# A change to a kernel

A Trainium2 kernel in Tile for eight cores. Each change is traced through the code before it is run; then its result is given, and at the end why.

## The inputs

From the reference program:

~~~python
kernel_name = 'mk_hybrid_d1_jaxref_r8_5f1b7d'
~~~

The reference program's inputs, by name, type and shape, before any split over the cores:

~~~text
L0_attn_a_x: bfloat16 [8, 512, 128]
L0_attn_a_w_qkv: bfloat16 [128, 384]
L0_attn_a_b_qkv: bfloat16 [384]
L0_attn_a_w_out: bfloat16 [128, 128]
L0_attn_a_b_out: bfloat16 [128]
L0_attn_a_ln_g: bfloat16 [128]
L0_attn_a_ln_b: bfloat16 [128]
L0_attn_b_Wq: bfloat16 [128, 128]
L0_attn_b_Wk: bfloat16 [128, 128]
L0_attn_b_Wv: bfloat16 [128, 128]
L0_attn_b_Wo: bfloat16 [128, 128]
L0_ffn_Wr: bfloat16 [8, 128]
L0_ffn_br: bfloat16 [8]
L0_ffn_W1: bfloat16 [8, 512, 128]
L0_ffn_b1: bfloat16 [8, 512]
L0_ffn_W2: bfloat16 [8, 128, 512]
L0_ffn_b2: bfloat16 [8, 128]
L0_ffn_ln_w: bfloat16 [128]
L0_ffn_ln_b: bfloat16 [128]
~~~

## The kernel

This version passes the check below.

~~~python
import numpy as np
import ml_dtypes
import concourse.bass as bass
import concourse.tile as tile
from concourse import mybir
F = mybir.dt.float32
B = mybir.dt.bfloat16
R = mybir.dt.float32r
ACT = mybir.ActivationFunctionType
ALU = mybir.AluOpType
AX = mybir.AxisListType
def input_shard_spec():
    return {"L0_attn_a_x": (("core_a", "core_b", "hbm"), None, None)}
def _consts():
    ident = np.eye(128, dtype=np.float32)
    cent = ident - 1.0 / 128.0
    blk = np.full((128, 128), -1e30, np.float32)
    for h in range(16):
        blk[8 * h:8 * h + 8, 8 * h:8 * h + 8] = 0.0
    caus = np.where(np.arange(128)[:, None] > np.arange(128)[None, :], -1e30, 0.0).astype(np.float32)
    fold = ident.copy()
    fold[:, 127] = -1.0
    fold[127, :] = 0.0
    rows = np.zeros((128, 3), np.float32)
    r = np.arange(128) % 32
    rows[:, 0] = (r == 24)
    rows[:, 1] = np.where((r >= 16) & (r < 24), -1.0, np.where(r == 24, 1.0, 0.0))
    rows[:, 2] = np.where((r >= 8) & (r < 16), -1.0, 0.0)
    return np.concatenate([ident, fold.T, caus, cent, blk, fold, rows, -ident[:, 0:8]], axis=1).astype(ml_dtypes.bfloat16)
def kernel(tc, ins, outs):
    nc = tc.nc
    V, A, G, T, S = nc.vector, nc.scalar, nc.gpsimd, nc.tensor, nc.sync
    I = {k[3:]: v for k, v in ins.items()}
    cb_d = nc.inline_tensor(_consts(), name="cb_np")
    with tc.sbuf_pool(name="per", bufs=1) as P, tc.sbuf_pool(name="wk", bufs=2) as W, \
            tc.psum_pool(name="big", bufs=2) as PB, tc.psum_pool(name="ac", bufs=1) as PA, tc.psum_pool(name="sm", bufs=1) as PS, \
            tc.psum_pool(name="half", bufs=2) as PY:
        def per(name, shape, dt):
            return P.tile(shape, dt, name=name)
        def view(t, shape):
            n = int(np.prod(shape[1:]))
            v = t[0:shape[0], 0:n]
            if len(shape) == 3:
                v = v.rearrange("p (a b) -> p a b", b=shape[2])
            return v
        def sm(shape, dt=F):
            return view(PS.tile([128, 512 if dt == F else 1024], dt, name="sm", tag="sm"), shape)
        def acc(shape):
            return view(PA.tile([128, 512], F, name="acc", tag="acc"), shape)
        def big(shape):
            return view(PB.tile([128, 1024], F, name="big", tag="big"), shape)
        def half(shape):
            return view(PY.tile([128, 512], F, name="half", tag="half"), shape)
        x = per("x", [128, 4, 128], B)
        cb = per("cb", [128, 779], B)
        wqkv = per("wqkv", [128, 384], B)
        gb = per("gb", [128, 2], B)
        brow = per("brow", [1, 512], B)
        wout = per("wout", [128, 128], B)
        w1n = per("w1n", [128, 32, 128], B)
        w1t = per("w1t", [128, 32, 128], B)
        w2t = per("w2t", [128, 4, 8, 128], B)
        wrn = per("wrn", [8, 128], B)
        brr = per("brr", [128, 8], B)
        b2p = per("b2p", [128, 128], B)
        lnwb = per("lnwb", [128, 2, 128], B)
        bw = per("bw", [128, 4, 128], B)
        row = lambda ap: ap.rearrange("(a d) -> a d", a=1)
        col = lambda ap: ap.rearrange("(p a) -> p a", a=1)
        zb = per("zb", [128, 512], B)
        G.memset(zb[:], 0.0)
        G.memset(brr[:], 0.0)
        G.memset(b2p[:], 0.0)
        S.dma_start(out=x[:], in_=I["attn_a_x"][0].rearrange("(h p b) d -> p h b d", p=128, b=2))
        A.dma_start(out=cb[:], in_=cb_d[:, :])
        A.dma_start(out=wqkv[:], in_=I["attn_a_w_qkv"][:, :])
        S.dma_start(out=gb[:, 0:1], in_=col(I["attn_a_ln_g"]))
        S.dma_start(out=gb[:, 1:2], in_=col(I["attn_a_ln_b"]))
        S.dma_start(out=brow[:, 0:384], in_=row(I["attn_a_b_qkv"]))
        S.dma_start(out=wout[:], in_=I["attn_a_w_out"][:, :])
        S.dma_start(out=brow[:, 384:512], in_=row(I["attn_a_b_out"]))
        S.dma_start_transpose(out=w1n[:].rearrange("p a b -> p (a b)"), in_=I["ffn_W1"].rearrange("e f d -> (e f) d"))
        S.dma_start(out=w1t[127:128, :, :], in_=I["ffn_b1"].rearrange("e (c p) -> (e c) p", p=128).unsqueeze(0))
        S.dma_start(out=wrn[:], in_=I["ffn_Wr"][:, :])
        S.dma_start(out=brr[127:128, :], in_=row(I["ffn_br"]))
        S.dma_start_transpose(out=w2t[:].rearrange("p c e h -> p c (e h)"), in_=I["ffn_W2"].rearrange("e h f -> (e h) f"))
        S.dma_start(out=b2p[0:8, :], in_=I["ffn_b2"][:, :])
        S.dma_start(out=lnwb[:, 0, :], in_=row(I["ffn_ln_w"]).broadcast_to([128, 128]))
        S.dma_start(out=lnwb[:, 1, :], in_=row(I["ffn_ln_b"]).broadcast_to([128, 128]))
        for i, n in enumerate(("Wq", "Wk", "Wv", "Wo")):
            S.dma_start(out=bw[:, i, :], in_=I["attn_b_" + n][:, :])
        identb, unfoldb, causb = cb[:, 0:128], cb[:, 128:256], cb[:, 256:384]
        centb, blkb, foldb = cb[:, 384:512], cb[:, 512:640], cb[:, 640:768]
        ident = per("ident", [128, 128], F)
        foldr = per("foldr", [128, 128], R)
        rows = per("rows", [128, 3], F)
        ones_row = per("ones_row", [1, 128], B)
        mhalf = per("mhalf", [128, 8], F)
        dum = per("dum", [128, 8], F)
        cwpad = per("cwpad", [128, 4, 128], B)
        vx = per("vx", [128, 4, 16, 9], B)
        wqP = per("wqP", [128, 512], R)
        wkP = per("wkP", [128, 512], R)
        wvt = per("wvt", [128, 128], R)
        wot = per("wot", [128, 128], B)
        wrt = per("wrt", [128, 8], R)
        xhb = [per("xhb%d" % h, [128, 256], B) for h in range(2)]
        xhr = [per("xhr%d" % h, [128, 256], R) for h in range(2)]
        xaT = per("xaT", [128, 512], R)
        kp = per("kp", [128, 4, 512], B)
        qs = per("qs", [128, 4, 512], B)
        x1 = per("x1", [128, 4, 128], F)
        x2 = [per("x2%d" % h, [128, 2, 128], F) for h in range(2)]
        x3 = [per("x3%d" % h, [128, 2, 128], F) for h in range(2)]
        x4 = [per("x4%d" % h, [128, 2, 128], B) for h in range(2)]
        every = [per("every%d" % h, [128, 8, 256], B) for h in range(2)]
        E = mybir.EngineType
        def rsqrt(out, in_):
            G.tensor_tensor(out=out, in0=in_, in1=mhalf[:, 0:in_.shape[1]], op=ALU.pow)
        class Stats:
            def __init__(self, blocks, eps, nm):
                n = len(blocks)
                st = W.tile([128, n, 6], F, name="st_" + nm, tag="st")
                self.ag = ag = W.tile([128, n, 2], F, name="ag_" + nm, tag="ag")
                ve = W.tile([128, n], F, name="ve_" + nm, tag="ve")
                self.rs = W.tile([128, n], F, name="rs_" + nm, tag="rs")
                for i, b in enumerate(blocks):
                    V.bn_stats(out=st[:, i, :], in_=b)
                for i in range(n):
                    V.bn_aggr(out=ag[:, i, :], in_=st[:, i, :])
                V.tensor_scalar(out=ve[:], in0=ag[:, :, 1], scalar1=eps, scalar2=None, op0=ALU.add)
                rsqrt(self.rs[:], ve[:])
        class Norm:
            def __init__(self, nm, xs):
                self.nm, self.xs = nm, xs
            def a(self):
                self.s = Stats([self.xs[:, b, :] for b in range(2)], 1e-5, self.nm)
            def b(self, eng=V):
                self.xh = W.tile([128, 2, 128], F, name="xh_" + self.nm, tag="xh")
                for b in range(2):
                    eng.tensor_scalar(out=self.xh[:, b, :], in0=self.xs[:, b, :], scalar1=self.s.ag[:, b, 0:1], scalar2=self.s.rs[:, b:b + 1],
                                    op0=ALU.subtract, op1=ALU.mult)
            def c(self):
                self.xp = sm([128, 256])
                for b in range(2):
                    T.transpose(self.xp[:, 128 * b:128 * b + 128], self.xh[:, b, :], ident[:])
        with tc.manual_schedule(engines={E.PE, E.Activation, E.DVE, E.Pool}):
            V.memset(mhalf[:], -0.5)
            V.memset(ones_row[:], 1.0)
            A.activation(dum[:], mhalf[:], ACT.Exp)
            for h in range(2):
                V.tensor_scalar(out=xhr[h][96:128, :], in0=zb[96:128, 0:256], scalar1=1.0, scalar2=None, op0=ALU.add)
                G.memset(xhb[h][96:128, :], 1.0)
            G.memset(cwpad[:], 0.0)
            wu = big([128, 1024])
            for k in range(8):
                T.matmul(wu[:, 512 * (k % 2):512 * (k % 2) + 512], lhsT=zb[:, 0:128], rhs=zb[:], start=True, stop=True)
            st = per("st_x", [128, 4, 6], F)
            ag = per("ag_x", [128, 4, 2], F)
            for b in range(4):
                V.bn_stats(out=st[:, b, :], in_=x[:, b, :])
            for b in range(4):
                V.bn_aggr(out=ag[:, b, :], in_=st[:, b, :])
            v2 = per("v2", [128, 8], F)
            V.tensor_scalar(out=v2[:, 0:4], in0=ag[:, :, 1], scalar1=1.0 + 1e-5, scalar2=1e-10, op0=ALU.mult, op1=ALU.add)
            r2 = per("r2", [128, 8], F)
            rsqrt(r2[:, 0:4], v2[:, 0:4])
            V.tensor_scalar(out=v2[:, 4:8], in0=ag[:, :, 1], scalar1=1e-5, scalar2=None, op0=ALU.add)
            rsqrt(r2[:, 4:8], v2[:, 4:8])
            xTp = sm([128, 512], B)
            for b in range(4):
                T.transpose(xTp[:, 128 * b:128 * b + 128], x[:, b, :], identb)
            xT = per("xT", [128, 512], B)
            gf = per("gf", [128, 2], F)
            V.tensor_copy(gf[:], gb[:])
            gc = per("gc", [128, 128], F)
            V.tensor_scalar(out=gc[:], in0=centb, scalar1=gf[:, 0:1], scalar2=None, op0=ALU.mult)
            wf = per("wf", [128, 384], F)
            A.copy(wf[:], wqkv[:])
            kvp = big([128, 2, 512])
            T.matmul(kvp[:, 0, 0:256], lhsT=gc[:], rhs=wf[:, 128:384], start=True, stop=True)
            cbp = kvp[:, 1, 0:256]
            T.matmul(cbp, lhsT=gb[:, 1:2].broadcast_to([128, 128]), rhs=wqkv[:, 128:384], start=True, stop=False)
            T.matmul(cbp, lhsT=ones_row[:], rhs=brow[:, 128:384], start=False, stop=True)
            A.copy(xT[:], xTp)
            wkv = per("wkv", [128, 2, 256], B)
            A.copy(wkv[:, 0, :], kvp[:, 0, 0:256])
            V.tensor_tensor(out=wkv[:, 1, :], in0=kvp[:, 0, 0:256], in1=wkv[:, 0, :], op=ALU.subtract)
            ckv = per("ckv", [128, 256], F)
            A.copy(ckv[:], cbp)
            aqp = sm([128, 129])
            T.matmul(aqp[:, 0:128], lhsT=wf[:, 0:128], rhs=gc[:], start=True, stop=True)
            T.matmul(aqp[:, 128:129], lhsT=wqkv[:, 0:128], rhs=gb[:, 1:2], start=True, stop=False)
            T.matmul(aqp[:, 128:129], lhsT=brow[:, 0:128], rhs=ones_row[:, 0:1], start=False, stop=True)
            aq = per("aq", [128, 130], F)
            A.copy(aq[:, 0:129], aqp)
            woutf = per("woutf", [128, 128], F)
            A.copy(woutf[:], wout[:])
            V.tensor_copy(ident[:], identb)
            kv = per("kv", [128, 4, 256], F)
            kvb = big([128, 4, 256])
            for k in range(2):
                for b in range(4):
                    T.matmul(kvb[:, b, :], lhsT=xT[:, 128 * b:128 * b + 128], rhs=wkv[:, k, :], start=k == 0 and b % 2 == 0, stop=k == 1, skip_group_check=True)
            for b in range(4):
                V.scalar_tensor_tensor(out=kv[:, b, :], in0=kvb[:, b, :], scalar=r2[:, b:b + 1], in1=ckv[:], op0=ALU.mult, op1=ALU.add)
            ktv = acc([128, 128])
            for b in range(4):
                T.matmul(ktv, lhsT=kv[:, b, 0:128], rhs=kv[:, b, 128:256], start=b == 0, stop=b == 3)
            def w1_prep(q):
                wp = big([128, 8, 128])
                for k in range(2):
                    T.matmul(wp[:, 4 * k:4 * k + 4, :], lhsT=unfoldb, rhs=w1n[:, 8 * q + 4 * k:8 * q + 4 * k + 4, :], start=True, stop=True)
                A.copy(w1t[0:127, 8 * q:8 * q + 8, :], wp[0:127])
            w1_prep(0)
            w1_prep(1)
            sk = per("sk", [128, 128], F)
            V.tensor_tensor(out=sk[:], in0=ktv, in1=blkb, op=ALU.add)
            nmx = per("nmx", [128, 3], F)
            V.tensor_reduce(out=nmx[:, 0:1], in_=sk[:], axis=AX.X, op=ALU.max, negate=True)
            xx = per("xx", [128, 4, 128], F)
            for b in range(2):
                V.tensor_scalar(out=xx[:, b, :], in0=x[:, b, :], scalar1=ag[:, b, 0:1], scalar2=r2[:, 4 + b:5 + b], op0=ALU.subtract, op1=ALU.mult)
            G.tensor_tensor(out=xx[:, 0:2], in0=xx[:, 0:2], in1=x[:, 0:2], op=ALU.add)
            A.activation(sk[:], sk[:], ACT.Exp, bias=nmx[:, 0:1], accum_out=nmx[:, 1:2])
            V.reciprocal(nmx[:, 2:3], nmx[:, 1:2])
            V.tensor_scalar(out=sk[:], in0=sk[:], scalar1=nmx[:, 2:3], scalar2=None, op0=ALU.mult)
            w1_prep(2)
            atp = sm([128, 129])
            T.matmul(atp, lhsT=sk[:], rhs=aq[:, 0:129], start=True, stop=True)
            for b in range(2, 4):
                V.tensor_scalar(out=xx[:, b, :], in0=x[:, b, :], scalar1=ag[:, b, 0:1], scalar2=r2[:, 4 + b:5 + b], op0=ALU.subtract, op1=ALU.mult)
            G.tensor_tensor(out=xx[:, 2:4], in0=xx[:, 2:4], in1=x[:, 2:4], op=ALU.add)
            at = per("at", [128, 129], F)
            V.tensor_copy(at[:], atp)
            mcp = big([128, 2, 512])
            mp, cyp = mcp[:, 0, 0:128], mcp[:, 1, 0:128]
            T.matmul(mp, lhsT=at[:, 0:128], rhs=woutf[:], start=True, stop=True)
            T.matmul(cyp, lhsT=at[:, 128:129].broadcast_to([128, 128]), rhs=woutf[:], start=True, stop=False)
            T.matmul(cyp, lhsT=ones_row[:], rhs=brow[:, 384:512], start=False, stop=True)
            mh = per("mh", [128, 2, 128], B)
            A.copy(mh[:, 0, :], mp)
            V.tensor_tensor(out=mh[:, 1, :], in0=mp, in1=mh[:, 0, :], op=ALU.subtract)
            cy = per("cy", [128, 128], F)
            A.copy(cy[:], cyp)
            ypp = sm([128, 4, 128])
            for b in range(4):
                for k in range(2):
                    T.matmul(ypp[:, b, :], lhsT=xT[:, 128 * b:128 * b + 128], rhs=mh[:, k, :], start=k == 0, stop=k == 1)
            wrp = acc([128, 8])
            T.matmul(wrp, lhsT=wrn[:], rhs=identb[0:8, 0:8], start=True, stop=False)
            T.matmul(wrp, lhsT=wrn[:, 127:128].broadcast_to([8, 128]), rhs=cb[0:8, 771:779], start=False, stop=False)
            T.matmul(wrp, lhsT=identb, rhs=brr[:], start=False, stop=True)
            w1_prep(3)
            hv = lambda t, h: t[:, 2 * h:2 * h + 2, :]
            cyb = cy[:].unsqueeze(1).broadcast_to([128, 2, 128])
            G.tensor_tensor(out=xx[:, 0:2], in0=xx[:, 0:2], in1=cyb, op=ALU.add)
            V.tensor_tensor(out=xx[:, 2:4], in0=xx[:, 2:4], in1=cyb, op=ALU.add)
            class FFN:
                def __init__(f, nm, hf, xs):
                    f.nm, f.hf, f.xs = nm, hf, xs
                    f.n = Norm(nm, xs)
                def evac_b(f, on_act=False):
                    (A.copy if on_act else V.tensor_copy)(xhb[f.hf][0:127, :], f.n.xp[0:127, :])
                def evac_r(f, on_act=False):
                    (A.copy if on_act else V.tensor_copy)(xhr[f.hf][0:127, :], f.n.xp[0:127, :])
                def router_a(f):
                    f.xb = W.tile([128, 2, 128], F, name="xb_" + f.nm, tag="xb")
                    G.tensor_tensor(out=f.xb[:], in0=f.xs, in1=lnwb[:, 1, :].unsqueeze(1).broadcast_to([128, 2, 128]), op=ALU.add)
                    f.lgp = sm([128, 2, 8])
                    for b in range(2):
                        T.matmul(f.lgp[:, b, :], lhsT=xhr[f.hf][:, 128 * b:128 * b + 128], rhs=wrt[:], start=True, stop=True)
                def router_b(f):
                    f.lg = W.tile([128, 2, 8], F, name="lg_" + f.nm, tag="lg")
                    f.mx = W.tile([128, 2, 8], F, name="mx_" + f.nm, tag="mx")
                    f.dd = W.tile([128, 3, 2], F, name="dd_" + f.nm, tag="dd")
                    f.cwa = W.tile([128, 2, 2, 8], F, name="cwa_" + f.nm, tag="cwa")
                    V.tensor_copy(f.lg[:], f.lgp)
                    for b in range(2):
                        V.max(out=f.mx[:, b, :], in_=f.lg[:, b, :])
                    V.tensor_tensor(out=f.dd[:, 0, :], in0=f.mx[:, :, 0], in1=f.mx[:, :, 1], op=ALU.subtract)
                    for k in range(2):
                        V.tensor_tensor(out=f.cwa[:, k], in0=f.lg[:], in1=f.mx[:, :, k:k + 1].broadcast_to([128, 2, 8]), op=ALU.is_ge)
                def router_c(f):
                    A.activation(f.dd[:, 1, :], f.dd[:, 0, :], ACT.Tanh, scale=0.5)
                    V.tensor_scalar(out=f.dd[:, 2, :], in0=f.dd[:, 1, :], scalar1=-0.5, scalar2=0.5, op0=ALU.mult, op1=ALU.add)
                    f.cw = W.tile([128, 2, 8], F, name="cw_" + f.nm, tag="cw")
                    for k in range(2):
                        V.tensor_tensor(out=f.cwa[:, k], in0=f.cwa[:, k], in1=f.dd[:, 1 + k, :].unsqueeze(2).broadcast_to([128, 2, 8]), op=ALU.mult)
                    V.tensor_tensor(out=f.cw[:], in0=f.cwa[:, 0], in1=f.cwa[:, 1], op=ALU.add)
                    V.tensor_copy(cwpad[:, 2 * f.hf:2 * f.hf + 2, 0:8], f.cw[:])
                def router_d(f):
                    ctp = sm([128, 256], B)
                    for b in range(2):
                        T.transpose(ctp[:, 128 * b:128 * b + 128], cwpad[:, 2 * f.hf + b, :], identb)
                    f.ct = W.tile([128, 256], B, name="ct_" + f.nm, tag="ct")
                    V.tensor_copy(f.ct[:], ctp)
                def zinit(f):
                    f.z = acc([128, 256])
                    for b in range(2):
                        o = f.z[:, 128 * b:128 * b + 128]
                        T.matmul(o, lhsT=xhr[f.hf][:, 128 * b:128 * b + 128], rhs=foldr[:], start=b == 0, stop=False, skip_group_check=True)
                        T.matmul(o, lhsT=f.ct[:, 128 * b:128 * b + 128], rhs=b2p[:], start=False, stop=False, skip_group_check=True)
                def up(f, e):
                    h = big([128, 4, 256])
                    for c in range(4):
                        T.matmul(h[:, c, :], lhsT=w1t[:, 4 * e + c, :], rhs=xhb[f.hf][:], start=True, stop=True)
                    g = W.tile([128, 4, 256], B, name="g", tag="g", bufs=3)
                    A.activation(g[:], h, ACT.Gelu)
                    return g
                def down(f, e, g):
                    y = half([128, 2, 128])
                    for b in range(2):
                        for c in range(4):
                            T.matmul(y[:, b, :], lhsT=g[:, c, 128 * b:128 * b + 128], rhs=w2t[:, c, e, :], start=c == 0, stop=c == 3)
                    ym = W.tile([128, 2, 128], B, name="ym", tag="ym", bufs=6)
                    V.tensor_tensor(out=ym[:], in0=y, in1=f.cw[:, :, e:e + 1].broadcast_to([128, 2, 128]), op=ALU.mult)
                    def zacc():
                        T.matmul(f.z, lhsT=identb, rhs=ym[:].rearrange("p a b -> p (a b)"), start=False, stop=e == 7, skip_group_check=True)
                    return zacc
                def tail_a(f):
                    f.tail_s()
                    f.tail_z()
                def tail_s(f):
                    f.s = Stats([f.z[:, 128 * b:128 * b + 128] for b in range(2)], 1e-12, f.nm + "z")
                def tail_z(f):
                    f.zt = W.tile([128, 2, 128], F, name="zt_" + f.nm, tag="zt")
                    for b in range(2):
                        V.scalar_tensor_tensor(out=f.zt[:, b, :], in0=f.z[:, 128 * b:128 * b + 128], scalar=f.s.ag[:, b, 0:1], in1=lnwb[:, 0, :],
                                               op0=ALU.subtract, op1=ALU.mult)
                def tail_b(f, xo):
                    for b in range(2):
                        V.scalar_tensor_tensor(out=xo[:, b, :], in0=f.zt[:, b, :], scalar=f.s.rs[:, b:b + 1], in1=f.xb[:, b, :], op0=ALU.mult, op1=ALU.add)
            def ffn_pair(fs, first, hooks):
                us = [(f, e) for f in fs for e in range(8)]
                gs, pend = {}, []
                def up(i):
                    if i < 16:
                        f, e = us[i]
                        gs[i] = f.up(e)
                up(0)
                for st in first:
                    st()
                up(1)
                for i, (f, e) in enumerate(us):
                    z = f.down(e, gs.pop(i))
                    if e == 4:
                        f.zinit()
                    if e == 0 or e >= 4:
                        for p in pend:
                            p()
                        pend = []
                    pend.append(z)
                    up(i + 2)
                    for st in hooks.get(i, ()):
                        st()
                for p in pend:
                    p()
            class Prep(Norm):
                def __init__(self, hf, xs):
                    super().__init__("b%d" % hf, xs)
                    self.hf = hf
                    self.hs = slice(256 * hf, 256 * hf + 256)
                def d(self):
                    V.tensor_copy(xaT[:, self.hs].rearrange("d (p b) -> d b p", b=2), self.xp.rearrange("d (b p) -> d b p", b=2))
                def strips(self, is_k, g0, gn, ps, on_act):
                    w, dst, c = (wkP, kp, 1) if is_k else (wqP, qs, 2)
                    pp = ps([128, gn, 256])
                    for k in range(gn):
                        T.matmul(pp[:, k, :], lhsT=w[:, 128 * (g0 + k):128 * (g0 + k) + 128], rhs=xaT[:, self.hs], start=True, stop=True)
                    hi = W.tile([128, 4, 256], B, name="hi", tag="hi", bufs=3)
                    (A.copy if on_act else V.tensor_copy)(hi[:, 0:gn], pp)
                    V.scalar_tensor_tensor(out=dst[:, g0:g0 + gn, self.hs], in0=hi[:, 0:gn], scalar=rows[:, c:c + 1], in1=pp, op0=ALU.mult, op1=ALU.add)
                def vals(self):
                    vp = sm([128, 2, 128])
                    for b in range(2):
                        blk = 2 * self.hf + b
                        T.matmul(vp[:, b, :], lhsT=xaT[:, 128 * blk:128 * blk + 128], rhs=wvt[:], start=True, stop=True)
                    for b in range(2):
                        A.copy(vx[:, 2 * self.hf + b, :, 0:8], vp[:, b, :].rearrange("p (h r) -> p h r", r=8))
            nu = [0]
            class Attn:
                def __init__(self, hf):
                    self.hf = hf
                def start(self):
                    self.pvt = acc([128, 288])
                    T.matmul(self.pvt, lhsT=zb[:, 0:128], rhs=zb[:, 0:288], start=True, stop=False, skip_group_check=True)
                def unit(self, blk, i):
                    nj = blk + 1
                    n = 128 * nj
                    gn = (4, 2, 1, 1)[blk]
                    g0, s0 = gn * (i // 2), 2 * (i % 2)
                    b = blk % 2
                    qb = slice(128 * blk, 128 * blk + 128)
                    nu[0] += 1
                    joint = nu[0] % 3 != 0
                    if joint:
                        t = PB.tile([128, 2, 512], F, name="big", tag="big")[:, :, 0:gn * n].rearrange("p s (g k) -> p s g k", g=gn)
                        o = [t[:, 0], t[:, 1]]
                    else:
                        o = [half([128, gn, n]), half([128, gn, n])]
                    for u in range(2):
                        T.matmul(o[u][:, :, 128 * blk:n], lhsT=causb, rhs=identb.unsqueeze(1).broadcast_to([128, gn, 128]), start=True, stop=False, skip_group_check=True)
                    for k in range(gn):
                        for u in range(2):
                            s = s0 + u
                            T.matmul(o[u][:, k, :], lhsT=qs[32 * s:32 * s + 24, g0 + k, qb], rhs=kp[32 * s:32 * s + 24, g0 + k, 0:n],
                                     start=False, stop=k == gn - 1, skip_group_check=True)
                    mn = W.tile([128, 2, 4], F, name="mn", tag="mn", bufs=6)
                    if joint:
                        V.tensor_reduce(out=mn[:, :, 0:gn], in_=t, axis=AX.X, op=ALU.max, negate=True)
                    else:
                        for u in range(2):
                            V.tensor_reduce(out=mn[:, u, 0:gn], in_=o[u], axis=AX.X, op=ALU.max, negate=True)
                    pt = W.tile([128, 1024], B, name="pt", tag="pt", bufs=6)
                    ptT = W.tile([128, 8, 128], B, name="ptT", tag="ptT", bufs=7)
                    pv = pt[:, 0:2 * gn * n].rearrange("p (s g k) -> p s g k", s=2, g=gn)
                    for u in range(2):
                        for k in range(gn):
                            A.activation(pv[:, u, k, :], o[u][:, k, :], ACT.Exp, bias=mn[:, u, k:k + 1])
                    S.dma_start_transpose(out=ptT[:, 0:2 * gn * nj, :], in_=pt[:, 0:2 * gn * n])
                    def prod():
                        for u in range(2):
                            for k in range(gn):
                                hh = 4 * (g0 + k) + s0 + u
                                for j in range(nj):
                                    T.matmul(self.pvt[:, 144 * b + 9 * hh:144 * b + 9 * hh + 9], lhsT=ptT[:, (u * gn + k) * nj + j, :], rhs=vx[:, j, hh, :],
                                             start=False, stop=False, skip_group_check=True)
                    return prod
                def e1(self):
                    pv3 = self.pvt.rearrange("p (h r) -> p h r", r=9)
                    rc = W.tile([128, 32], F, name="rc", tag="rc")
                    V.reciprocal(rc[:], pv3[:, :, 8])
                    self.ob = W.tile([128, 2, 128], B, name="ob", tag="ob")
                    V.tensor_tensor(out=self.ob[:].rearrange("p a (h r) -> p (a h) r", r=8), in0=pv3[:, :, 0:8], in1=rc[:].unsqueeze(2).broadcast_to([128, 32, 8]), op=ALU.mult)
                def e2(self):
                    self.otp = sm([128, 256], B)
                    for b in range(2):
                        T.transpose(self.otp[:, 128 * b:128 * b + 128], self.ob[:, b, :], identb)
                def e3(self):
                    self.ot = W.tile([128, 256], B, name="ot", tag="ot")
                    V.tensor_copy(self.ot[:], self.otp)
                def e4(self):
                    ov = self.ot[:].rearrange("d (p b) -> d b p", b=2)
                    self.yp = sm([128, 2, 128])
                    for b in range(2):
                        T.matmul(self.yp[:, b, :], lhsT=ov[:, b, :], rhs=wot[:], start=True, stop=True)
                def e5(self):
                    V.tensor_tensor(out=x3[self.hf][:], in0=self.yp, in1=x2[self.hf][:], op=ALU.add)
            def fill(n):
                o = sm([128, 512])
                for k in range(n):
                    T.matmul(o, lhsT=identb, rhs=w1n[:, 0:4, :], start=True, stop=True)
            def attn_w_prep():
                bwp = sm([128, 512], B)
                for i in range(4):
                    T.transpose(bwp[:, 128 * i:128 * i + 128], bw[:, i, :], identb)
                for w, c, k in ((wqP, 0, float(8 ** -0.5)), (wkP, 128, 1.0)):
                    V.tensor_scalar(out=w[:].rearrange("p (h t r) -> p h t r", t=4, r=8)[:, :, 0:3, :],
                                    in0=bwp[:, c:c + 128].rearrange("p (h r) -> p h r", r=8).unsqueeze(2).broadcast_to([128, 16, 3, 8]),
                                    scalar1=k, scalar2=None, op0=ALU.mult)
                V.tensor_copy(wvt[:], bwp[:, 256:384])
                V.tensor_copy(wot[:], bwp[:, 384:512])
            def send(h):
                with tc.collective(replica_groups=[list(range(8))], shared_outs=[every[h][:]], sems=1) as cc:
                    (recv,) = cc.sems
                    cc.remote_dma_broadcast_einops(every[h][:], x4[h][:].rearrange("p a b -> p (a b)"), remote_sem=recv, repeat="R p f -> S p R f")
                    cc.wait_inc(recv, 16, acquire=[every[h][:]])
                S.dma_start(out=outs[0].rearrange("r (h p b) d -> h p r (b d)", p=128, b=2)[h], in_=every[h][:])
            f0, f1 = FFN("f0", 0, hv(x1, 0)), FFN("f1", 1, hv(x1, 1))
            for b in range(2):
                V.scalar_tensor_tensor(out=x1[:, b, :], in0=ypp[:, b, :], scalar=r2[:, b:b + 1], in1=xx[:, b, :], op0=ALU.mult, op1=ALU.add)
            f0.n.a()
            for b in range(2, 4):
                V.scalar_tensor_tensor(out=x1[:, b, :], in0=ypp[:, b, :], scalar=r2[:, b:b + 1], in1=xx[:, b, :], op0=ALU.mult, op1=ALU.add)
            V.tensor_copy(wrt[:], wrp)
            f0.n.b()
            f1.n.a()
            f0.n.c()
            f0.evac_b(True)
            f0.evac_r(True)
            V.tensor_copy(foldr[:], foldb)
            f1.n.b()
            def consts():
                V.tensor_scalar(out=wqP[:], in0=zb[:], scalar1=1.0, scalar2=None, op0=ALU.mult)
                V.tensor_scalar(out=wkP[:], in0=zb[:], scalar1=1.0, scalar2=None, op0=ALU.mult)
                V.tensor_copy(rows[:], cb[:, 768:771])
                V.memset(vx[:], 1.0)
            p0, p1 = Prep(0, x2[0]), Prep(1, x2[1])
            ffn_pair([f0, f1], [f0.router_a, f0.router_b, f0.router_c], {
                0: [f1.n.c, f1.evac_b, lambda: f1.evac_r(True)],
                1: [f0.router_d],
                2: [f1.router_a, f1.router_b],
                3: [f1.router_c],
                4: [consts],
                5: [f1.router_d],
                6: [attn_w_prep],
                8: [f0.tail_a],
                9: [lambda: f0.tail_b(x2[0]), p0.a],
                10: [p0.b],
                11: [p0.c, p0.d],
                12: [lambda: p0.strips(True, 0, 2, sm, False)],
                13: [lambda: p0.strips(False, 0, 2, half, True)],
                14: [lambda: p0.strips(True, 2, 2, sm, False)],
                15: [lambda: p0.strips(False, 2, 2, half, True)],
            })
            a0, a1 = Attn(0), Attn(1)
            g0, g1 = FFN("g0", 0, x3[0][:]), FFN("g1", 1, x3[1][:])
            prods = []
            def U(blk, i):
                prods.append((a0 if blk < 2 else a1).unit(blk, i))
                if len(prods) > 5:
                    prods.pop(0)()
            def pop(n):
                for _ in range(min(n, len(prods))):
                    prods.pop(0)()
            def flush():
                while prods:
                    prods.pop(0)()
            f1.tail_a()
            p0.vals()
            U(0, 0)
            f1.tail_b(x2[1])
            p1.a()
            U(0, 1)
            a0.start()
            p1.b()
            U(1, 0)
            p1.c()
            p1.d()
            U(1, 1)
            p1.strips(True, 0, 4, big, True)
            U(1, 2)
            p1.strips(False, 0, 4, big, True)
            U(1, 3)
            p1.vals()
            U(2, 0)
            U(2, 1)
            U(2, 2)
            U(2, 3)
            U(2, 4)
            a0.e1()
            a1.start()
            U(2, 5)
            a0.e2()
            a0.e3()
            U(2, 6)
            a0.e4()
            a0.e5()
            U(2, 7)
            g0.n.a()
            U(3, 0)
            g0.n.b()
            U(3, 1)
            g0.n.c()
            U(3, 2)
            g0.evac_b()
            g0.evac_r()
            U(3, 3)
            g0.router_a()
            U(3, 4)
            g0.router_b()
            for i in range(5, 8):
                U(3, i)
            g0.router_c()
            fill(6)
            ffn_pair([g0, g1], [], {
                0: [lambda: pop(3)],
                1: [flush, a1.e1, g0.router_d],
                2: [a1.e2, a1.e3],
                3: [a1.e4, a1.e5, g1.n.a],
                4: [g1.n.b],
                5: [g1.n.c, g1.evac_b, lambda: g1.evac_r(True)],
                6: [g1.router_a, g1.router_b],
                7: [g1.router_c],
                9: [g0.tail_s, g1.router_d],
                10: [g0.tail_z],
                11: [lambda: g0.tail_b(x4[0][:]), lambda: send(0)],
            })
            g1.tail_a()
            g1.tail_b(x4[1][:])
            send(1)
~~~

## The check

Each version is built for the chip and then run in the instruction-level simulator with its race detector on. The run must end, and the outputs must be finite and agree with the reference within bounds. A version can fail by a data race, a semaphore race, a deadlock, NaN or inf, wrong values, a read of memory that it has not written, or a refusal by the build. The simulator fills memory that was never written with NaN and refuses most reads of bytes that still belong to an earlier tile. Tile gives a tile its slot at its first write; tiles of one tag take their slots in the order in which the code first writes them, while other ready work may be reordered; a deadlock over slots is found when the kernel is built.

## Change 1, to the kernel above

~~~diff
--- before.py
+++ after.py
@@ -331,7 +331,7 @@
                 def tail_b(f, xo):
                     for b in range(2):
                         V.scalar_tensor_tensor(out=xo[:, b, :], in0=f.zt[:, b, :], scalar=f.s.rs[:, b:b + 1], in1=f.xb[:, b, :], op0=ALU.mult, op1=ALU.add)
-            def ffn_pair(fs, first, hooks):
+            def ffn_pair(fs, first, hooks, warm=0):
                 us = [(f, e) for f in fs for e in range(8)]
                 gs, pend = {}, []
                 def up(i):
@@ -342,6 +342,8 @@
                 for st in first:
                     st()
                 up(1)
+                if warm:
+                    fill(warm)
                 for i, (f, e) in enumerate(us):
                     z = f.down(e, gs.pop(i))
                     if e == 4:
@@ -412,6 +414,15 @@
                     else:
                         for u in range(2):
                             V.tensor_reduce(out=mn[:, u, 0:gn], in_=o[u], axis=AX.X, op=ALU.max, negate=True)
+                    def soft():
+                        self.soft(blk, i, o, mn)
+                    return soft
+                def soft(self, blk, i, o, mn):
+                    nj = blk + 1
+                    n = 128 * nj
+                    gn = (4, 2, 1, 1)[blk]
+                    g0, s0 = gn * (i // 2), 2 * (i % 2)
+                    b = blk % 2
                     pt = W.tile([128, 1024], B, name="pt", tag="pt", bufs=6)
                     ptT = W.tile([128, 8, 128], B, name="ptT", tag="ptT", bufs=7)
                     pv = pt[:, 0:2 * gn * n].rearrange("p (s g k) -> p s g k", s=2, g=gn)
@@ -426,7 +437,7 @@
                                 for j in range(nj):
                                     T.matmul(self.pvt[:, 144 * b + 9 * hh:144 * b + 9 * hh + 9], lhsT=ptT[:, (u * gn + k) * nj + j, :], rhs=vx[:, j, hh, :],
                                              start=False, stop=False, skip_group_check=True)
-                    return prod
+                    prods.append(prod)
                 def e1(self):
                     pv3 = self.pvt.rearrange("p (h r) -> p h r", r=9)
                     rc = W.tile([128, 32], F, name="rc", tag="rc")
@@ -447,8 +458,8 @@
                         T.matmul(self.yp[:, b, :], lhsT=ov[:, b, :], rhs=wot[:], start=True, stop=True)
                 def e5(self):
                     V.tensor_tensor(out=x3[self.hf][:], in0=self.yp, in1=x2[self.hf][:], op=ALU.add)
-            def fill(n):
-                o = sm([128, 512])
+            def fill(n, ps=sm):
+                o = ps([128, 512])
                 for k in range(n):
                     T.matmul(o, lhsT=identb, rhs=w1n[:, 0:4, :], start=True, stop=True)
             def attn_w_prep():
@@ -476,6 +487,7 @@
             V.tensor_copy(wrt[:], wrp)
             f0.n.b()
             f1.n.a()
+            fill(4, half)
             f0.n.c()
             f0.evac_b(True)
             f0.evac_r(True)
@@ -500,16 +512,18 @@
                 10: [p0.b],
                 11: [p0.c, p0.d],
                 12: [lambda: p0.strips(True, 0, 2, sm, False)],
-                13: [lambda: p0.strips(False, 0, 2, half, True)],
-                14: [lambda: p0.strips(True, 2, 2, sm, False)],
-                15: [lambda: p0.strips(False, 2, 2, half, True)],
-            })
+                14: [lambda: p0.strips(False, 0, 2, sm, False)],
+            }, 2)
             a0, a1 = Attn(0), Attn(1)
             g0, g1 = FFN("g0", 0, x3[0][:]), FFN("g1", 1, x3[1][:])
-            prods = []
-            def U(blk, i):
-                prods.append((a0 if blk < 2 else a1).unit(blk, i))
-                if len(prods) > 5:
+            prods, softs = [], []
+            def U(blk, i, *misc):
+                softs.append((a0 if blk < 2 else a1).unit(blk, i))
+                for m in misc:
+                    m()
+                if len(softs) > 1:
+                    softs.pop(0)()
+                if len(prods) > 4:
                     prods.pop(0)()
             def pop(n):
                 for _ in range(min(n, len(prods))):
@@ -517,51 +531,30 @@
             def flush():
                 while prods:
                     prods.pop(0)()
-            f1.tail_a()
-            p0.vals()
-            U(0, 0)
-            f1.tail_b(x2[1])
-            p1.a()
-            U(0, 1)
-            a0.start()
-            p1.b()
-            U(1, 0)
-            p1.c()
-            p1.d()
-            U(1, 1)
-            p1.strips(True, 0, 4, big, True)
-            U(1, 2)
-            p1.strips(False, 0, 4, big, True)
-            U(1, 3)
-            p1.vals()
-            U(2, 0)
-            U(2, 1)
-            U(2, 2)
-            U(2, 3)
+            st = lambda p, k, g: (lambda: p.strips(k, g, 2, sm, True))
+            U(1, 0, f1.tail_a, a0.start)
+            U(1, 1, st(p0, True, 2), lambda: f1.tail_b(x2[1]))
+            U(1, 2, st(p0, False, 2), p1.a)
+            U(1, 3, p0.vals, p1.b)
+            U(0, 0, p1.c, p1.d)
+            U(0, 1, st(p1, True, 0))
+            U(2, 0, st(p1, False, 0))
+            U(2, 1, st(p1, True, 2))
+            U(2, 2, st(p1, False, 2))
+            U(2, 3, p1.vals)
             U(2, 4)
             a0.e1()
             a1.start()
             U(2, 5)
-            a0.e2()
-            a0.e3()
-            U(2, 6)
-            a0.e4()
-            a0.e5()
-            U(2, 7)
-            g0.n.a()
-            U(3, 0)
-            g0.n.b()
-            U(3, 1)
-            g0.n.c()
-            U(3, 2)
-            g0.evac_b()
-            g0.evac_r()
-            U(3, 3)
-            g0.router_a()
-            U(3, 4)
-            g0.router_b()
-            for i in range(5, 8):
+            U(2, 6, a0.e2, a0.e3)
+            U(2, 7, a0.e4, a0.e5)
+            U(3, 0, g0.n.a)
+            U(3, 1, g0.n.b)
+            U(3, 2, g0.n.c, g0.evac_b, g0.evac_r)
+            U(3, 3, g0.router_a, g0.router_b)
+            for i in range(4, 8):
                 U(3, i)
+            softs.pop(0)()
             g0.router_c()
             fill(6)
             ffn_pair([g0, g1], [], {
@@ -576,7 +569,7 @@
                 9: [g0.tail_s, g1.router_d],
                 10: [g0.tail_z],
                 11: [lambda: g0.tail_b(x4[0][:]), lambda: send(0)],
-            })
+            }, 2)
             g1.tail_a()
             g1.tail_b(x4[1][:])
             send(1)
~~~

### Trace

1. Hunks in order.
- `ffn_pair` gains `warm=0`, and `fill(warm)` after `up(1)`: tag "sm", one bank.
- `unit` stops after the row maxima and returns `soft`. The exps, transpose DMA and `prod` move to `Attn.soft`, which appends to `prods`. Tags "pt", "ptT" and the live span of "big"/"half" are touched.
- `fill` gains `ps=sm`, and `fill(4, half)` is added before `f0.n.c()`.
- Hooks 13 to 15 become one hook 14, `p0.strips(False, 0, 2, sm, False)`. The K and Q strips of p0 for groups 2 and 3 leave the first pair.
- `U(blk, i, *misc)` runs the unit, then misc, then one older soft, then one prod if more than 4 are queued.
- The attention list is reordered: block 1 goes first, with strips and Prep steps passed as misc.
- The second `ffn_pair` gets `warm` 2.

2. `fill(2)` in the first pair: does it disturb the "sm" slot? `f0.router_a` writes `lgp`, and `router_b` copies it out with `V.tensor_copy(f.lg[:], f.lgp)` before `up(1)`, so the slot has had its last reader in code order. The next user is `f1.n.c` in hook 0. `fill(4, half)` takes a "half" slot of 512 fp32, exactly one bank, and `w1n` is loaded by DMA. Operands are bf16 SBUF with a PSUM output, legal for TensorE. Closed.

3. Names in `soft`: `nj, n, gn, g0, s0, b` are recomputed, while `o` and `mn` are passed. The joint case's `t` is not needed, because `o = [t[:, 0], t[:, 1]]`. `prods` is bound by `prods, softs = [], []` before the first call. `fill` is defined before either `ffn_pair` call. Names resolve.

4. Queue counts. After the N-th U, N-1 softs have run, so N-1 prods are appended. A pop occurs first at N=6 (five queued, 5 > 4), and N-5 have been popped thereafter. Block 0 and 1 units number 2 + 4 = 6. `U(2, 4)` is the 11th call, with 6 popped, so every a0 prod precedes `a0.e1()`. The 12th call pops the first a1 prod, after `a1.start()`. After 22 units and the extra `softs.pop(0)()`, 22 are appended and 17 popped, leaving 5: `pop(3)` takes three and `flush` two, before `a1.e1`. The accumulation bookkeeping holds.

5. Slots with the one-unit delay. `joint = nu[0] % 3 != 0` gives big, big, half pair, repeating. Unit 4 needs a "big" slot; soft 1 was issued in call 2, so unit 1's slot has its last reader listed. Unit 6 needs both "half" slots; soft 3 ran in call 4. At most 5 prods wait after a soft, within 7 "ptT" buffers. "mn" has 6 buffers with two live. No slot cycle appears here.

6. `f1.tail_a` and `a0.start` in call 1: `a0.start` allocates "acc" after `tail_z` read `f.z`, so the order is right. `p0.vals` is in call 4 and the first prod that reads `vx` is in call 6. Closed.

7. Do the strips exist when each unit reads them? In `U`, the first statement is `softs.append((a0 if blk < 2 else a1).unit(blk, i))`. The call to `unit` is evaluated there, so its score matmuls are issued before `for m in misc: m()`. Strips passed as misc therefore serve only later units.
- Call 1, `U(1, 0, ...)`: gn = 2, g0 = 2*(0//2) = 0. It reads `qs` and `kp` groups 0 and 1, written by hooks 14 and 12. Good.
- Call 2, `U(1, 1, st(p0, True, 2), ...)`: g0 = 0 again, good. Its misc then writes `kp[:, 2:4, 0:256]`.
- Call 3, `U(1, 2, st(p0, False, 2), p1.a)`: g0 = 2*(2//2) = 2, s0 = 0, qb = 128:256. The matmul takes `lhsT=qs[32 * s:32 * s + 24, g0 + k, qb]`, that is `qs[0:24, 2, 128:256]` for s=0, k=0, then s=1 and group 3. `kp` groups 2 and 3 were written in call 2. Who wrote `qs` groups 2 and 3?

8. The writers of `qs` are the `strips` calls with `is_k` False, through `out=dst[:, g0:g0 + gn, self.hs]`. Up to call 3 only hook 14 has run, with g0=0, gn=2: groups 0 and 1. The old hook 15, `p0.strips(False, 2, 2, half, True)`, is deleted. Its replacement `st(p0, False, 2)` is misc of call 3, issued after the unit. `qs = per("qs", [128, 4, 512], B)` has no memset, unlike `cwpad` or `zb`. So the stationary operand is bytes that nothing has written. No semaphore can repair it: in code order the read precedes the write, so the later strip write is made to wait for the read, a WAR edge. The schedule is manual on PE, and both the score matmul and the strip's matmul sit on that queue in this order.

9. The same pattern recurs. Call 7, `U(2, 0, st(p1, False, 0))`: qb = 256:384, group 0, while p1's Q strip for columns 256:512 comes after it. Its K strip was misc of call 6, `U(0, 1, st(p1, True, 0))`, so K is ready but Q is not. The later calls are covered: `U(2, 1)` reads group 0, and `U(2, 2)` reads group 1, both written in call 7. `U(2, 4)` needs groups 2 and 3, written as misc of calls 9 (Q) and 8 (K), before call 11. Block 0's calls 5 and 6 need groups 0 to 3 over columns 0:128, complete after call 3. So exactly calls 3 and 7 read early.

10. Single-slot "sm" for the strips: each strip is read out by `A.copy` and the `scalar_tensor_tensor` before the next "sm" user in code order; `p1.d` empties `xp` in call 5 before call 6's strip. "hi" has 3 buffers. These are sound, and `scalar_tensor_tensor` takes one PSUM tensor input (`pp`), `hi` being in SBUF, as the Trainium skill's PSUM page requires.

11. Weighing: bookkeeping and slots hold, but the matmul in call 3 takes never-written `qs[.., 2:4, 128:256]` on every schedule. Left alone, those NaN fillings would run through the maxima and exps into the output; the fault itself, met first, is the unwritten read. Forecast: failure at that read, with call 7 a second instance.

Verdict before the run: it reads memory that it has not written, or goes out of bounds (chance of passing: 4 in 100).

### Result

The version read memory that it had not written, or went out of bounds.

~~~text
concourse.bass_interp.WorkerFailure: Worker process crashed during simulation: 1 (exit code 1), 2 (exit code 1), 3 (exit code 1), 4 (exit code 1), 5 (exit code 1), 6 (exit code 1), 7 (exit code 1), 8 (exit code 1)
Worker 1 raised RuntimeError: Attempt to read data for sbuf tensor qs_169 (id: 40) accessed memory that's uninitialized
(The other workers' errors are in this exception's `raised`, and on stderr.)
~~~

## Trying a fix

Steps 7 to 9 found this fault. The tensor `qs_169` in the message is `qs`: call 3, `U(1, 2, ...)`, reads its groups 2 and 3 before misc `st(p0, False, 2)` writes them. Call 7, `U(2, 0, ...)`, repeats the slip with `st(p1, False, 0)`. Each Q strip must move one call earlier.

~~~diff
--- before.py
+++ after.py
@@ -534,10 +534,10 @@
             st = lambda p, k, g: (lambda: p.strips(k, g, 2, sm, True))
             U(1, 0, f1.tail_a, a0.start)
-            U(1, 1, st(p0, True, 2), lambda: f1.tail_b(x2[1]))
-            U(1, 2, st(p0, False, 2), p1.a)
+            U(1, 1, st(p0, True, 2), st(p0, False, 2), lambda: f1.tail_b(x2[1]))
+            U(1, 2, p1.a)
             U(1, 3, p0.vals, p1.b)
             U(0, 0, p1.c, p1.d)
-            U(0, 1, st(p1, True, 0))
-            U(2, 0, st(p1, False, 0))
+            U(0, 1, st(p1, True, 0), st(p1, False, 0))
+            U(2, 0)
             U(2, 1, st(p1, True, 2))
             U(2, 2, st(p1, False, 2))
~~~

Both Q strips now precede the units that read them: calls 3 and 7 find K and Q written. Inputs are ready, since `xaT` is filled by hook 11 and by `p1.d` in call 5. Two strips in a row share the one "sm" slot, but each is fully read before the next in code order, and "hi" has 3 buffers. Queue counts stay as they were. The remaining risk is a second fault hidden behind the first read. Chance of passing: 90 in 100.

The patched version passed the check.

The pass confirms that with both Q strips moved the run ends with correct values; neither move was tested alone, nor the patched version run on a chip. The patch cures the fault by code order: each Q strip's write now precedes the first unit that reads it, so Tile makes the read wait for the write. Calls 2 and 6 now carry two strips through the one "sm" slot, calls 3 and 7 none. "must move one call earlier" is too strong: by code order `st(p0, False, 2)` could also stand in call 1 (not run).

## Why change 1 failed

Where nothing has written the bytes before, a read ahead of its first write in code order sees unwritten bytes, since Tile makes the later write wait for the read. The rule comes from the code and the failing run. Before the change, hook 15 held `p0.strips(False, 2, 2, half, True)`, and `p1.strips(False, 0, 4, big, True)` stood before `U(2, 0)`. On a chip the fault would remain: the matmul would take whatever bytes SBUF held as queries and give wrong scores (not run).

The trace in hindsight. The forecast was right, and by the right cause. Steps 7 and 8 decided it: evaluating `unit` before `misc`, then listing which `strips` calls had written `qs` by the third call. The queue counts of step 4 agree with a recount. One detail of step 9 is false: `U(2, 4)` has gn = 1 and g0 = 4//2 = 2, so it reads group 2 alone, and group 3 is first read for these columns by `U(2, 6)`. Both groups are written before those reads, so the step's conclusion stands. Step 10 names `A.copy` for each strip, but the strips of hooks 12 and 14 pass `on_act` as `False` and are copied by `V.tensor_copy`; they too are read out before the next "sm" user in code order.

The second instance from step 9, `U(2, 0)`, was mended in the patched version together with the first, so no run showed it failing by itself. The result settles that the read stops the run; step 11's route of NaN through the maxima was never reached (not run).

To carry over. When a software pipeline takes side work as callbacks, check whether the helper runs them before or after its own body, and for each call list which groups and columns of the shared buffer are already written when the body reads them.
